# A change to a kernel

A Trainium2 kernel in raw Bass. Each change is traced through the code before it is run; then its result is given, and at the end why.

## The inputs

The reference program's inputs, by name, type and shape:

~~~text
x: float32 [32, 128, 128]
ctx_1024: float32 [32, 128, 128]
g_xattn: float32 [4]
g_ffn: float32 [4]
L0_xattn_Wq: float32 [128, 1024]
L0_xattn_bq: float32 [1024]
L0_xattn_Wk: float32 [128, 1024]
L0_xattn_bk: float32 [1024]
L0_xattn_Wv: float32 [128, 1024]
L0_xattn_bv: float32 [1024]
L0_xattn_Wo: float32 [1024, 128]
L0_xattn_bo: float32 [128]
L0_ffn_gate_w: float32 [8, 128]
L0_ffn_w1: float32 [8, 128, 128]
L0_ffn_b1: float32 [8, 128]
L0_ffn_w2: float32 [8, 128, 128]
L0_ffn_b2: float32 [8, 128]
L0_ffn_w3: float32 [8, 128, 128]
L0_ffn_b3: float32 [8, 128]
L0_ffn_sw1: float32 [256, 128]
L0_ffn_sw2: float32 [256, 128]
L0_ffn_sw3: float32 [128, 256]
L1_xattn_igate_kernel: float32 [384, 4]
L1_xattn_igate_bias: float32 [4]
L1_xattn_fgate_kernel: float32 [384, 4]
L1_xattn_fgate_bias: float32 [4]
L1_xattn_rms_scale: float32 [32]
L1_ffn_gate_w: float32 [8, 128]
L1_ffn_lb_bias: float32 [8]
L1_ffn_expert_gate_w: float32 [8, 64, 128]
L1_ffn_expert_up_w: float32 [8, 64, 128]
L1_ffn_expert_down_w: float32 [8, 128, 64]
L1_ffn_shared_gate_w: float32 [128, 128]
L1_ffn_shared_up_w: float32 [128, 128]
L1_ffn_shared_down_w: float32 [128, 128]
L2_xattn_ln_m_g: float32 [128]
L2_xattn_ln_m_b: float32 [128]
L2_xattn_ln_l_g: float32 [128]
L2_xattn_ln_l_b: float32 [128]
L2_xattn_Wq: float32 [128, 1024]
L2_xattn_Wkv: float32 [128, 2048]
L2_xattn_Wout: float32 [1024, 128]
L2_ffn_router_w: float32 [8, 128]
L2_ffn_router_b: float32 [8]
L2_ffn_fc1_w: float32 [8, 512, 128]
L2_ffn_fc1_b: float32 [8, 512]
L2_ffn_fc2_w: float32 [8, 128, 512]
L2_ffn_fc2_b: float32 [8, 128]
L2_ffn_layer_scale: float32 [8, 128]
L3_xattn_Wq: float32 [128, 128]
L3_xattn_Wk: float32 [128, 128]
L3_ffn_ln1_weight: float32 [128]
L3_ffn_ln1_bias: float32 [128]
L3_ffn_ln2_weight: float32 [128]
L3_ffn_ln2_bias: float32 [128]
L3_ffn_qkv_weight: float32 [192, 128]
L3_ffn_proj_weight: float32 [128, 128]
L3_ffn_router_weight: float32 [128, 8]
L3_ffn_moe_w1: float32 [8, 128, 256]
L3_ffn_moe_w2: float32 [8, 256, 128]
~~~

## The kernel

This version passes the check below. Parts that the changes do not touch are left out, as marked.

~~~python
from contextlib import ExitStack
import numpy as np
import concourse.bass as bass
from concourse import mybir
F32 = mybir.dt.float32
BF16 = mybir.dt.bfloat16
ALU = mybir.AluOpType
ACT = mybir.ActivationFunctionType
AX = mybir.AxisListType
ds = bass.ds
P = 128
NB = 32
D = 128
G4 = 4
NG = NB // G4
E = 8
BANK = 512
LN_EPS = 1e-5
class Chain:
    def __init__(self, eng, sem, base=0):
        self.eng, self.sem, self.base, self.n = eng, sem, base, 0
# ... lines 22 to 38 left out
class Space:
# ... lines 40 to 46 left out
    def sb(self, name, shape, dt=F32):
        return self.ctx.enter_context(self.nc.sbuf_tensor(f"{self.name}_{name}", shape, dt))
    def ps(self, name, shape, dt=F32):
        return self.ctx.enter_context(self.nc.psum_tensor(f"{self.name}_{name}_ps", shape, dt))
    def sem(self, name):
        sem = self.sem_ctx.enter_context(self.nc.semaphore(f"{self.name}_{name}"))
        if self.sem_ctx is not self.ctx:
            self.stage.sems.append(sem)
        return sem
# ... lines 56 to 63 left out
        for sem in last:
# ... lines 65 to 76 left out
    def wait(self, eng):
        eng.wait_ge(self.arrived, 16 * len(self.loads))
# ... lines 79 to 137 left out
    f.norms = f.add(s.sb("l2_norms", [P, 4])[:, :], d["L2_norms"])
# ... lines 139 to 151 left out
    f.norms = f.add(s.sb("l3_norms", [P, 4])[:, :], d["L3_norms"])
# ... lines 153 to 155 left out
    f.cols = k.rows[:, :, :].rearrange("p b d -> p (b d)")
# ... lines 157 to 159 left out
def normalise(nc, k, name, source="x", twice=False, gain=None, shift=None, gate_w=None, logits=None, arriving=None,
              fetch=(), gains=None, attended=None):
    with ExitStack() as ctx:
        s = Space(nc, ctx, name, k)
        raw = {"x": k.x, "rows": k.rows}[source]
        stats = s.sb("stats", [P, NB, 6])
        mean, var, dif, rstd, rstd2, veps, veps2, shift_by = (s.sb(n, [P, NB]) for n in (
# ... lines 167 to 169 left out
        scale = rstd2 if twice else rstd
# ... lines 171 to 188 left out
        with nc.Block() as block:
# ... lines 190 to 260 left out
            def _(pe):
                def turn(g):
                    pe.wait_ge(normed, (g + 1) * len(by_dve))
                    if by_act:
                        pe.wait_ge(act_normed, (g + 1) * len(by_act))
                    if g >= BANKS:
                        pe.wait_ge(evacuated, g - BANKS + 1)
                    for j in range(G4):
                        ins = pe.transpose(turned_ps[g % BANKS][:, j * P:(j + 1) * P], stage[g % 2][:, j, :], k.ident[:, :])
                    ins.then_inc(turned, 1)
# ... lines 271 to 288 left out
            def _(act):
# ... lines 290 to 294 left out
                def keep_some(g):
                    act.wait_ge(shift_ready, g // (NG // 2) + 1)
                    for t in range(g * G4, (g + 1) * G4):
                        act.activation(k.rows[:, t, :], raw[:, t, :], ACT.Identity, scale=rstd[:, t:t + 1],
                                       bias=shift_by[:, t:t + 1]).then_inc(rows_kept, 1)
                def norm_some(g):
# ... lines 301 to 303 left out
                    for j in by_act:
                        t = g * G4 + j
                        act.activation(stage[g % 2][:, j, :], raw[:, t, :], ACT.Identity, scale=scale[:, t:t + 1],
                                       bias=shift_by[:, t:t + 1]).then_inc(act_normed, 1)
# ... lines 308 to 346 left out
def normalise_measured(nc, k, name, twice=False, gain=None, shift=None, keep_rows=False, gate_w=None, columns=None,
# ... lines 348 to 350 left out
    with ExitStack() as ctx:
        s = Space(nc, ctx, name, k)
        mean, var, dif, scale, veps, shift_by = (s.sb(n, [P, NB]) for n in ("mean", "var", "dif", "scale", "veps", "shift_by"))
# ... lines 354 to 362 left out
        (chain, veps_ready, rstd_ready, scale_ready, normed, act_normed, turned, evacuated, logit_mm, logit_out) = (
            s.sem(n) for n in ("chain", "veps_ready", "rstd_ready", "scale_ready", "normed", "act_normed", "turned",
                               "evacuated", "logit_mm", "logit_out"))
        def normed_at(g):
            return k.rows[:, g * G4:(g + 1) * G4, :] if keep_rows else stage[g % 2][:, :, :]
        with nc.Block() as block:
# ... lines 369 to 409 left out
            def _(pe):
                def turn(g):
                    pe.wait_ge(normed, (g + 1) * len(by_dve))
                    pe.wait_ge(act_normed, (g + 1) * len(by_act))
                    if g >= BANKS:
                        pe.wait_ge(evacuated, g - BANKS + 1)
                    for j in range(G4):
                        ins = pe.transpose(turned_ps[g % BANKS][:, j * P:(j + 1) * P], normed_at(g)[:, j, :], k.ident[:, :])
                    ins.then_inc(turned, 1)
# ... lines 419 to 435 left out
            def _(act):
                if gain is not None:
                    gains.wait(act)
                def norm_some(g):
                    act.wait_ge(scale_ready, g // 2 + 1)
                    if not keep_rows and g >= 2:
                        act.wait_ge(turned, g - 1)
                    for j in by_act:
                        t = g * G4 + j
                        act.activation(normed_at(g)[:, j, :], k.x[:, t, :], ACT.Identity, scale=scale[:, t:t + 1],
                                       bias=shift_by[:, t:t + 1]).then_inc(act_normed, 1)
                def take(g):
                    act.wait_ge(turned, g + 1)
# ... lines 449 to 456 left out
                    else:
                        act.activation(place, turned_cols, ACT.Identity,
                                       scale=gain, bias=shift).then_inc(evacuated, 1)
# ... lines 460 to 466 left out
            def _(pool):
                pool.wait_ge(veps_ready, 1)
                for some in parts:
                    pool.tensor_tensor(scale[:, some], veps[:, some], k.neg_half[:, some], ALU.pow).then_inc(rstd_ready, 1)
def l0_attention(nc, k):
# ... lines 472 to 476 left out
    with ExitStack() as ctx:
# ... lines 478 to 502 left out
        def wait(eng, sem, q, per_tile, value):
            n = q * (BODY * per_tile) + value
            if not isinstance(q, int) or n >= 1:
                eng.wait_ge(sem, n)
# ... lines 507 to 520 left out
        with nc.Block() as block:
# ... lines 522 to 530 left out
            def _(pe):
# ... lines 532 to 538 left out
                def queries(q, c):
                    for half in two:
                        wait(pe, v_out, q, 2, 2 * (c - 1) + half + 1)
                        project(half, wq, k.cols[:, ds(tile(q, c) * P, P)]).then_inc(q_mm, 1)
# ... lines 543 to 588 left out
            def _(act):
                w.wait(act)
                def exps(half):
                    def run(q, c):
                        for g in (2 * half, 2 * half + 1):
                            wait(act, nm_ready, q, 4, 4 * c + g + 1)
                            for h, chunk, i, p0 in heads(g):
                                act.activation(probs[c % 2][:, h, :], score[g][:, i * P:(i + 1) * P], ACT.Exp,
                                               bias=nm[:, h:h + 1], accum_out=sums[c % 2][:, h:h + 1]
# ... lines 598 to 628 left out
            def _(dve):
# ... lines 630 to 665 left out
                def measure(q, c):
                    wait(dve, x_done, q, 1, c + 1)
                    dve.bn_stats(k.stats[:, ds(tile(q, c), 1), :].rearrange("p o s -> p (o s)"),
                                 k.x[:, ds(tile(q, c), 1), :].rearrange("p o d -> p (o d)")).then_inc(k.measured, 1)
# ... lines 670 to 681 left out
def l0_route(nc, k):
    with ExitStack() as ctx:
# ... lines 684 to 690 left out
        chain, shifted, exped, mask_ready, turned, taken = (s.sem(n) for n in (
            "chain", "shifted", "exped", "mask_ready", "turned", "taken"))
        with nc.Block() as block:
            zero_last_stage(block, k)
            @block.sync
            def _(sp):
                for half in range(2):
                    cols = slice(half * NB // 2 * P, (half + 1) * NB // 2 * P)
                    sp.wait_ge(taken, NG // 2 * (half + 1))
                    sp.dma_start(k.code_rows[:, cols], rows[:, cols]).then_inc(k.code_out, 16)
            @block.vector
            def _(dve):
                link = Chain(dve, chain)
                link(dve.tensor_reduce(red[:, :], k.logits[:, :, :], AX.X, ALU.max))
                dve.tensor_tensor(p[:, :, :], k.logits[:, :, :], per_row(red[:, :], E), ALU.subtract).then_inc(shifted, 1)
# ... lines 706 to 714 left out
                for g in range(NG):
                    dve.wait_ge(turned, g + 1)
# ... lines 717 to 722 left out
            def _(pe):
                pe.wait_ge(mask_ready, 1)
                for g in range(NG):
                    for j in range(G4):
                        ins = pe.transpose(turned_ps[g][0:E, j * P:(j + 1) * P], mask[:, g * G4 + j, :], k.ident[:, :])
                    ins.then_inc(turned, 1)
def l0_mixture(nc, k):
# ... lines 730 to 733 left out
    with ExitStack() as ctx:
# ... lines 735 to 741 left out
        h_ps, x3_ps, x2_ps, y_ps = ([s.ps(f"{n}{i}", [P, BANK]) for i in two] for n in ("h", "x3", "x2", "y"))
        code_in = [[s.sem(f"code_in{i}{n}") for n in range(E // QUART)] for i in two]
        (xs_ready, h_mm, x3_mm, x2_mm, y_mm, silu_done, x3_ready, shared_ready, x2_out, masked, summed, y_used) = (
            s.sem(n) for n in ("xs_ready", "h_mm", "x3_mm", "x2_mm", "y_mm", "silu_done", "x3_ready", "shared_ready",
                               "x2_out", "masked", "summed", "y_used"))
# ... lines 747 to 750 left out
        with nc.Block() as block:
# ... lines 752 to 789 left out
            def _(pe):
# ... lines 791 to 827 left out
                def turn(g):
                    pe.wait_ge(summed, (g + 1) * E)
                    if g >= 2:
                        pe.wait_ge(y_used, g - 1)
                    for j in range(G4):
                        ins = pe.transpose(y_ps[g % 2][:, j * P:(j + 1) * P], acc[g % 2][:, j * P:(j + 1) * P], k.ident[:, :])
                    ins.then_inc(y_mm, 1)
# ... lines 835 to 865 left out
            def _(dve):
# ... lines 867 to 893 left out
                def add_rows(g):
                    dve.wait_ge(y_mm, g + 1)
                    xt = k.x[:, g * G4:(g + 1) * G4, :]
                    dve.scalar_tensor_tensor(out=xt, in0=y_ps[g % 2][:, :].rearrange("p (t d) -> p t d", t=G4),
                                             scalar=k.tg[:, 4:5], in1=xt, op0=ALU.mult, op1=ALU.add
                                             ).then_inc(y_used, 1)
                def measure(g):
                    dve.wait_ge(y_used, g + 1)
                    for t in range(g * G4, (g + 1) * G4):
                        dve.bn_stats(k.stats[:, t, :], k.x[:, t, :]).then_inc(k.measured, 1)
# ... lines 904 to 923 left out
def l1_gates(nc, k):
    NH = 4
    with ExitStack() as ctx:
# ... lines 927 to 929 left out
        bias = s.sb("bias", [2 * NH, 1])
# ... lines 931 to 934 left out
        ctx_rows, norms = k.ctx_v_w.rows, k.l2n_w.norms
        stats = s.sb("stats", [P, NB, 6])
        mean, dif, var, rstd = (s.sb(n, [P, NB]) for n in ("mean", "dif", "var", "rstd"))
        STAGES, HALF = 4, NB // 2
        normed = [s.sb(f"normed{i}", [P, G4, D]) for i in range(STAGES)]
        turned_ps = ps[2:6]
        (measured, moments, mean_ready, var_ready, rstd_ready, rows_ready, rows_turned, cols_ready) = (s.sem(n) for n in (
            "measured", "moments", "mean_ready", "var_ready", "rstd_ready", "rows_ready", "rows_turned", "cols_ready"))
        (joined, loaded, gate_mm, gate_out, spread, chain, sized, softened, ready, turned, copied) = (
            s.sem(n) for n in ("joined", "loaded", "gate_mm", "gate_out", "spread", "chain", "sized", "softened", "ready",
                               "turned", "copied"))
        with nc.Block() as block:
            zero_last_stage(block, k)
            @block.sync
            def _(sp):
                sp.dma_start(w[:, :, :], k.d["L1_gates"]).then_inc(loaded, 16)
                sp.dma_start(bias[:, :], k.d["L1_gate_bias"]).then_inc(loaded, 16)
                sp.wait_ge(gate_out, NG)
                for dst, h0 in ((ig, 0), (fg, NH)):
                    for h in range(NH):
                        sp.dma_start(dst[h:P:NH, :],
                                     gates[h0 + h:h0 + h + 1, :].rearrange("o (b s) -> o b s", b=NB)
                                     ).then_inc(spread, 16)
# ... lines 958 to 960 left out
            def _(pool):
                pool.wait_ge(var_ready, 1)
                for i in range(2):
                    half = slice(HALF * i, HALF * i + HALF)
                    pool.tensor_tensor(rstd[:, half], var[:, half], k.neg_half[:, 0:HALF], ALU.pow).then_inc(rstd_ready, 1)
            @block.tensor
            def _(pe):
                k.ctx_cols_w.wait(pe)
                pe.wait_ge(joined, 1)
                for g in range(NG):
                    cols = slice(g * BANK, (g + 1) * BANK)
# ... lines 972 to 974 left out
                def turn(g):
                    pe.wait_ge(rows_ready, g + 1)
                    if g >= STAGES:
                        pe.wait_ge(cols_ready, g - STAGES + 1)
                    else:
                        pe.wait_ge(gate_out, NG)
                    for j in range(G4):
                        ins = pe.transpose(turned_ps[g % STAGES][:, j * P:(j + 1) * P], normed[g % STAGES][:, j, :], k.ident[:, :])
                    ins.then_inc(rows_turned, 1)
# ... lines 984 to 986 left out
                pe.transpose(ps[0][:, 0:P], a[:, :], k.ident[:, :]).then_inc(turned, 1)
                pe.wait_ge(ready, 2)
                pe.transpose(ps[1][:, 0:P], em[:, :], k.ident[:, :]).then_inc(turned, 1)
# ... lines 990 to 992 left out
            def _(act):
                k.l2n_w.wait(act)
                def take_cols(g):
                    act.wait_ge(rows_turned, g + 1)
                    act.activation(k.ctx_normed[:, g * G4:(g + 1) * G4, :],
                                   turned_ps[g % STAGES][:, :].rearrange("p (t s) -> p t s", t=G4), ACT.Identity,
                                   scale=norms[:, 0:1], bias=norms[:, 1:2]).then_inc(cols_ready, 1)
# ... lines 1000 to 1002 left out
                act.activation(size[:, :], size[:, :], ACT.Exp, scale=-1.0).then_inc(softened, 1)
                act.wait_ge(softened, 1)
                act.activation(size[:, :], size[:, :], ACT.Ln, bias=1.0).then_inc(softened, 1)
# ... lines 1006 to 1008 left out
                act.activation(em[:, :], top[:, :], ACT.Exp, scale=-1.0).then_inc(ready, 1)
# ... lines 1010 to 1012 left out
            def _(dve):
                dve.wait_ge(loaded, 32)
                dve.tensor_tensor(w[:, 1, :], w[:, 1, :], w[:, 2, :], ALU.add).then_inc(joined, 1)
                for g in range(NG):
# ... lines 1017 to 1021 left out
                    for t in range(g * G4, (g + 1) * G4):
                        dve.bn_stats(stats[:, t, :], ctx_rows[:, t, :]).then_inc(measured, 1)
                link = Chain(dve, chain)
                dve.wait_ge(measured, NB)
                even_mean, even_m2, odd_mean, odd_m2 = (stats[:, :, i] for i in (1, 2, 4, 5))
                dve.tensor_tensor(dif[:, :], even_mean, odd_mean, ALU.subtract).then_inc(moments, 1)
                dve.tensor_tensor(mean[:, :], even_mean, odd_mean, ALU.add).then_inc(moments, 1)
                dve.tensor_tensor(var[:, :], even_m2, odd_m2, ALU.add).then_inc(moments, 1)
                dve.wait_ge(moments, 3)
                dve.tensor_scalar(mean[:, :], mean[:, :], 0.5, None, ALU.mult).then_inc(mean_ready, 1)
                dve.tensor_scalar(var[:, :], var[:, :], 1.0 / D, LN_EPS, ALU.mult, ALU.add).then_inc(moments, 1)
                link(dve.scalar_tensor_tensor(out=dif[:, :], in0=dif[:, :], scalar=0.25, in1=dif[:, :],
                                              op0=ALU.mult, op1=ALU.mult))
                dve.wait_ge(moments, 4)
                dve.tensor_tensor(var[:, :], var[:, :], dif[:, :], ALU.add).then_inc(var_ready, 1)
                dve.wait_ge(mean_ready, 1)
                def norm_rows(g):
                    dve.wait_ge(rstd_ready, g // (NG // 2) + 1)
                    if g >= STAGES:
                        dve.wait_ge(rows_turned, g - STAGES + 1)
                    for j in range(G4):
                        t = g * G4 + j
                        ins = dve.tensor_scalar(normed[g % STAGES][:, j, :], ctx_rows[:, t, :], mean[:, t:t + 1], rstd[:, t:t + 1],
                                                ALU.subtract, ALU.mult)
                    ins.then_inc(rows_ready, 1)
                for g in range(4):
                    norm_rows(g)
                dve.wait_ge(spread, 16 * 2 * NH)
                link(dve.tensor_scalar(low[:, :], fg[:, :], 0.0, None, ALU.min))
                link(dve.tensor_scalar(size[:, :], fg[:, :], 0.0, None, ALU.max))
                dve.tensor_tensor(size[:, :], size[:, :], low[:, :], ALU.subtract).then_inc(sized, 1)
# ... lines 1053 to 1063 left out
                dve.wait_ge(turned, 1)
                dve.tensor_copy(k.aT[:, :], ps[0][:, 0:P]).then_inc(copied, 1)
                dve.wait_ge(turned, 2)
                dve.tensor_scalar(k.emT[:, :], ps[1][:, 0:P], 1e-6, None, ALU.add).then_inc(copied, 1)
                dve.wait_ge(copied, 2)
def l1_attention(nc, k):
    NH, HD = 4, 32
    SC = HD ** -0.5
    PAIRS = NB // 2
    with ExitStack() as ctx:
# ... lines 1074 to 1076 left out
        RING = 4
        shift = [s.sb(f"shift{i}", [P, 2, NH * P]) for i in range(RING)]
# ... lines 1079 to 1109 left out
        with nc.Block() as block:
# ... lines 1111 to 1134 left out
            def _(pool):
# ... lines 1136 to 1154 left out
                def finish_pair(b):
# ... lines 1156 to 1163 left out
                    pool.tensor_tensor(rs[i][:, :], ss[i][:, :], k.neg_half[:, 0:2 * NH], ALU.pow).then_inc(rs_ready, 1)
                take_v(0)
                take_v(1)
                for b in range(PAIRS):
                    if b + 2 < PAIRS:
# ... lines 1169 to 1173 left out
            def _(pe):
                def scores(n):
                    cols = slice(n * P, (n + 1) * P)
                    if n:
                        pe.wait_ge(c_ready, n)
                    for h in range(NH):
                        rows = slice(HD * h, HD * h + HD)
                        ins = pe.matmul(s_ps[:, h, 0:P], k.ctx_cols_w.cols[rows, cols], k.cols[rows, cols],
# ... lines 1182 to 1195 left out
                def project_ahead(job):
# ... lines 1197 to 1199 left out
                    cols = k.ctx_normed[:, t, :]
                    if job % 2 == 0:
                        for i in range(4):
                            at = (4 * half + i) * P
                            ins = pe.matmul(kv_ps[0][:, i * P:(i + 1) * P], kv_w.wk[:, at:at + P], cols, start=True, stop=True)
                    else:
                        ins = pe.matmul(kv_ps[1][:, :], cols, kv_w.wv[:, half * BANK:(half + 1) * BANK], start=True, stop=True)
# ... lines 1207 to 1219 left out
            def _(act):
# ... lines 1221 to 1224 left out
                def decays(n):
# ... lines 1226 to 1228 left out
                    for h in range(NH):
                        ins = act.activation(decay[n % 2][:, h, :], shift[n // 2 % RING][:, n % 2, h * P:(h + 1) * P], ACT.Exp,
                                             bias=k.aT[:, NH * n + h:NH * n + h + 1])
# ... lines 1232 to 1242 left out
            def _(dve):
# ... lines 1244 to 1287 left out
                def measure(b):
                    dve.wait_ge(x_done, b + 1)
                    for t in (2 * b, 2 * b + 1):
                        dve.bn_stats(k.stats[:, t, :], k.x[:, t, :]).then_inc(k.measured, 1)
# ... lines 1292 to 1295 left out
                for n in range(NB + 4):
# ... lines 1297 to 1299 left out
                    if n % 2 == 0:
                        if 0 <= n // 2 - 1 < PAIRS:
                            sums(n // 2 - 1)
                        if 0 <= n // 2 - 2 < PAIRS:
                            add(n // 2 - 2)
                    else:
                        if 0 <= n // 2 - 1 < PAIRS:
                            squares(n // 2 - 1)
                        if 0 <= n // 2 - 2 < PAIRS:
                            measure(n // 2 - 2)
def l1_route(nc, k):
    with ExitStack() as ctx:
# ... lines 1312 to 1320 left out
        turned_ps = [s.ps(f"turned{i}", [P, BANK]) for i in range(TURNS)]
        sum_ps = s.ps("sum", [P, BANK])
        chain, biased, squashed, mask_ready, part_ready, turned, summed, used, act_used = (s.sem(n) for n in (
            "chain", "biased", "squashed", "mask_ready", "part_ready", "turned", "summed", "used", "act_used"))
        with nc.Block() as block:
            zero_last_stage(block, k)
            @block.sync
            def _(sp):
                for half in range(2):
                    cols = slice(half * NB // 2 * P, (half + 1) * NB // 2 * P)
                    sp.wait_ge(used, NG // 4 * (half + 1))
                    sp.wait_ge(act_used, NG // 4 * (half + 1))
                    sp.dma_start(k.mask_code[:, cols], rows[:, cols]).then_inc(k.mask_out, 16)
            @block.scalar
            def _(act):
                act.wait_ge(biased, 1)
                act.activation(p[:, :, :], p[:, :, :], ACT.Sigmoid).then_inc(squashed, 1)
                for g in range(1, NG, 2):
                    act.wait_ge(turned, g + 1)
# ... lines 1340 to 1342 left out
            def _(dve):
# ... lines 1344 to 1363 left out
                for g in range(0, NG, 2):
                    dve.wait_ge(turned, g + 1)
# ... lines 1366 to 1368 left out
            def _(pe):
                def turn(g):
                    if g >= TURNS:
                        pe.wait_ge(act_used if g % 2 else used, (g - TURNS) // 2 + 1)
                    for j in range(G4):
                        ins = pe.transpose(turned_ps[g % TURNS][0:E, j * P:(j + 1) * P], mask[:, g * G4 + j, :], k.ident[:, :])
                    ins.then_inc(turned, 1)
                pe.wait_ge(mask_ready, 1)
                for g in range(TURNS):
                    turn(g)
# ... lines 1379 to 1381 left out
                for g in range(TURNS, NG):
                    turn(g)
def l1_mixture(nc, k):
    PAIRS, NC, RING = E // 2, E // 2 + 1, 4
    with ExitStack() as ctx:
        s = Space(nc, ctx, "l1f", k)
        w, wn = k.l1f_w, k.l2f_w
        w_gate, w_up, w_down = w.w_gate, w.w_up, w.w_down
        two = range(2)
        hidden = [s.sb(f"hidden{i}", [P, NC, BANK]) for i in two]
        chosen = [s.sb(f"chosen{i}", [P, BANK]) for i in range(RING)]
# ... lines 1393 to 1398 stand in the diff
        with nc.Block() as block:
            zero_last_stage(block, k)
            @block.sync
            def _(sp):
                def load(i):
                    g, c = i // PAIRS, i % PAIRS
                    if i >= RING:
                        sp.wait_ge(masked, i - RING + 1)
                    for n in two:
                        sp.dma_start(chosen[i % RING][64 * n:64 * n + 64, :],
                                     k.mask_code[2 * c + n, g * BANK:(g + 1) * BANK].partition_broadcast(64)
                                     ).then_inc(chosen_in[i % RING], 16)
                sp.wait_ge(k.mask_out, 32)
                for i in range(RING):
                    load(i)
                for i in range(NG * PAIRS):
                    keys.keep_one(sp, i)
                    if i + RING < NG * PAIRS:
                        load(i + RING)
# ... lines 1418 to 1423 stand in the diff
                        pool.wait_ge(chosen_in[i % RING], 32 * (i // RING + 1))
# ... lines 1425 to 1436 stand in the diff
                w.wait(pe)
                def layers(g, c):
                    n = g * NC + c
                    cols = k.cols[:, g * BANK:(g + 1) * BANK]
                    if n >= 2:
                        pe.wait_ge(silu_done, n - 1)
                        pe.wait_ge(multiplied, n - 1)
                    pe.matmul(g_ps[n % 2][:, :], w_gate[:, c, :], cols, start=True, stop=True).then_inc(g_mm, 1)
                    pe.matmul(u_ps[n % 2][:, :], w_up[:, c, :], cols, start=True, stop=True).then_inc(u_mm, 1)
                def output(g):
# ... lines 1447 to 1470 stand in the diff
                    for c in range(NC):
                        n = g * NC + c
                        act.wait_ge(g_mm, n + 1)
# ... lines 1474 to 1481 stand in the diff
                for e in range(E):
                    rows = slice(64 * (e % 2), 64 * (e % 2) + 64)
                    dve.tensor_scalar(w_down[rows, e // 2, :], w_down[rows, e // 2, :],
                                      k.expert_weight[rows, e:e + 1], None, ALU.mult).then_inc(scaled, 1)
                def add(g):
                    dve.wait_ge(y_mm, g + 1)
                    xt = k.x[:, g * G4:(g + 1) * G4, :]
# ... lines 1489 to 1496 stand in the diff
                        dve.wait_ge(u_mm, n + 1)
                        if c < PAIRS:
                            dve.wait_ge(masked, g * PAIRS + c + 1)
                        else:
                            dve.wait_ge(silu_done, n + 1)
                        if c == 0 and g >= 2:
                            dve.wait_ge(y_mm, g - 1)
                        dve.tensor_tensor(hidden[g % 2][:, c, :], u_ps[n % 2][:, :], gate[n % 3][:, :], ALU.mult
# ... lines 1505 to 1511 stand in the diff
    SC = DK ** -0.5
    ROUNDS = NB * H // H8
    BODY, FIRST, LAST_LAG = 2, 4, 2
    LOOPS = (ROUNDS - 1 - FIRST) // BODY
    TILE = 1 / BODY
    two = range(2)
    with ExitStack() as ctx:
        s = Space(nc, ctx, "l2a", k)
        w = k.l2w_w
        wq, wk, wv, wo = w.wq, w.wk, w.wv, w.wo
        qT = s.sb("qT", [P, 4, P])
# ... lines 1523 to 1537 left out
        def wait(eng, sem, q, per_round, value, most=None):
            n = q * int(BODY * per_round) + value
            if isinstance(q, int) and most is not None:
                n = min(n, most)
            if not isinstance(q, int) or n >= 1:
                eng.wait_ge(sem, n)
# ... lines 1544 to 1561 left out
        def own_of(q, c):
            return k.cols[:, ds(tile(q, c) * P, P)]
        with nc.Block() as block:
# ... lines 1565 to 1578 left out
            def _(pool):
                def scale(q, c, a):
# ... lines 1581 to 1589 left out
                schedule(pool, [(place_tile, 1), (part(scale, 0), 0), (part(scale, 1), 0)])
            @block.tensor
            def _(pe):
# ... lines 1593 to 1637 left out
                def turn_probs(q, c, a):
                    wait(pe, scaled, q, 2, 2 * c + a + 1)
                    for j in two:
# ... lines 1641 to 1648 left out
                        for h in range(Q4):
                            ins = pe.transpose(side[j][:, h * P:(h + 1) * P], probs[c % 2][a][:, h, j * P:(j + 1) * P],
                                               k.ident[:, :])
# ... lines 1652 to 1664 left out
                def output(q, c):
# ... lines 1666 to 1669 left out
                    for i in range(4):
                        ins = pe.matmul(side[0][:, 0:D], oT[:, i, :], wo[:, 4 * (c % 2) + i, :], start=(i == 0),
# ... lines 1672 to 1677 left out
            def _(act):
                def exps(a, odd):
                    def run(q, c):
                        wait(act, nm_ready, q, 4, 4 * c + 2 * a + odd + 1)
                        wait(act, p_mm, q, 4, 4 * (c - 2) + 2 * (a + 1))
                        for i in two:
                            act.activation(probs[c % 2][a][:, 2 * i + odd, :], s_ps[a][odd][:, i * KV:(i + 1) * KV], ACT.Exp,
                                           bias=nm[c % 2][a][:, i, odd:odd + 1],
# ... lines 1686 to 1705 left out
            def _(dve):
# ... lines 1707 to 1737 left out
                def measure(q, c):
                    if c % 2:
                        wait(dve, x_done, q, 1, c + 1)
                        dve.bn_stats(k.stats[:, ds(tile(q, c), 1), :].rearrange("p o s -> p (o s)"),
                                     k.x[:, ds(tile(q, c), 1), :].rearrange("p o d -> p (o d)")).then_inc(k.measured, 1)
# ... lines 1743 to 1745 left out
def last_mixture(nc, k, name, gate, capacity, w):
    with ExitStack() as ctx:
# ... lines 1748 to 1764 left out
        with nc.Block() as block:
# ... lines 1766 to 1836 left out
            def _(dve):
                link = Chain(dve, chain)
                link(dve.tensor_reduce(red[:, :], k.logits[:, :, :], AX.X, ALU.max))
                dve.tensor_tensor(p[:, :, :], k.logits[:, :, :], per_row(red[:, :], E), ALU.subtract).then_inc(shifted, 1)
# ... lines 1841 to 1882 left out
def l3_attention(nc, k):
# ... lines 1884 to 1891 left out
    GT = 2
# ... lines 1893 to 1897 left out
    with ExitStack() as ctx:
# ... lines 1899 to 1922 left out
        stats = s.sb("stats", [P, GT, 6])
        dif, both, spread, mean, rstd, shift = (s.sb(n, [P, GT]) for n in (
            "dif", "both", "spread", "mean", "rstd", "shift"))
        normed = s.sb("normed", [P, GT, D])
# ... lines 1927 to 1953 left out
        (summed, h_mm, act_done, o_mm, y_ready, x_added, w_staged, wT_mm, wT_ready, bias_mm, bias_ready,
         base_step, measured, norm_step, norm_done, turned, cols_ready) = (s.sem(n) for n in (
# ... lines 1956 to 1959 left out
        def wait(eng, sem, q, per_element, value):
            n = q * int(BODY * per_element) + value
            if not isinstance(q, int) or n >= 1:
                eng.wait_ge(sem, n)
# ... lines 1964 to 1990 left out
        with nc.Block() as block:
# ... lines 1992 to 2006 left out
            def _(pool):
# ... lines 2008 to 2071 left out
                def norm_scale(q, g):
# ... lines 2073 to 2075 left out
                    wait(pool, measured, q, 1, GT * (g + 1))
                    wait(pool, turned, q, GROUP, g)
                    even_mean, even_m2, odd_mean, odd_m2 = (stats[:, :, i] for i in (1, 2, 4, 5))
                    pool.tensor_tensor(dif[:, :], even_mean, odd_mean, ALU.subtract).then_inc(norm_step, 1)
                    pool.tensor_tensor(both[:, :], even_mean, odd_mean, ALU.add).then_inc(norm_step, 1)
                    pool.tensor_tensor(spread[:, :], even_m2, odd_m2, ALU.add).then_inc(norm_step, 1)
# ... lines 2082 to 2091 left out
                    pool.tensor_tensor(spread[:, :], spread[:, :], dif[:, :], ALU.add).then_inc(norm_step, 1)
                    done(8)
                    pool.tensor_tensor(rstd[:, :], spread[:, :], k.neg_half[:, 0:GT], ALU.pow).then_inc(norm_step, 1)
                    done(9)
                    pool.tensor_tensor(shift[:, :], mean[:, :], rstd[:, :], ALU.mult).then_inc(norm_step, 1)
# ... lines 2097 to 2100 left out
            def _(pe):
                w.wait(pe)
                wf.wait(pe)
                def queries(q, c):
                    wait(pe, s_ready, q, NQ, NQ * c)
                    wait(pe, q_ready, q, 1, c)
                    wait(pe, cols_ready, q, GROUP, c // GT + 1)
# ... lines 2108 to 2151 left out
                def turn_weights(q, g):
                    wait(pe, w_staged, q, GROUP, g + 1)
                    wait(pe, cols_ready, q, GROUP, g - 1)
# ... lines 2155 to 2158 left out
                def bias_rows(q, g):
                    wait(pe, wT_ready, q, GROUP, g + 1)
                    wait(pe, cols_ready, q, GROUP, g)
# ... lines 2162 to 2165 left out
                def turn_rows(q, g):
# ... lines 2167 to 2172 left out
                    ins.then_inc(turned, 1)
# ... lines 2174 to 2196 left out
            def _(act):
# ... lines 2198 to 2201 left out
                def take_cols(q, g):
                    wait(act, turned, q, GROUP, g + 1)
                    act.activation(k.cols[:, ds(first_tile(q, g) * P, WIDE)], misc_ps[:, 0:WIDE], ACT.Copy).then_inc(cols_ready, 1)
# ... lines 2205 to 2209 left out
                def take_y(q, u, x):
# ... lines 2211 to 2214 left out
                    for n in range(2 * GT):
                        e = expert(u, 2 * x + n // GT)
                        ins = act.activation(y[x][:, n, :], output_bank(u, x)[:, n * D:(n + 1) * D], ACT.Copy,
                                             scale=w_stage[u // GT % 2][:, n % GT, e:e + 1])
                    ins.then_inc(y_ready, 1)
                def exps(q, c, n):
# ... lines 2221 to 2223 left out
                    for h in range(Q4 * n, Q4 * n + Q4):
                        ins = act.activation(probs[c % 2][:, h, :], score[c % 4][:, h, :], ACT.Exp,
                                             bias=nm[c % 2][:, h:h + 1]).then_inc(probs_done, 1)
# ... lines 2227 to 2237 left out
                def gelu(q, u, at):
# ... lines 2239 to 2242 left out
                    for n in two:
                        ins = act.activation(hidden[x][:, 2 * i + n, :], h_ps[i][:, n * WIDE:(n + 1) * WIDE], ACT.Gelu,
                                             bias=b1[:, e, 2 * i + n:2 * i + n + 1])
# ... lines 2246 to 2255 left out
                def norm_rows(q, g):
                    wait(act, norm_step, q, NORM_STEPS * GROUP, NORM_STEPS * (g + 1))
                    wait(act, turned, q, GROUP, g)
                    for j in range(GT):
                        xt = k.x[:, ds(first_tile(q, g) + j, 1), :].rearrange("p o d -> p (o d)")
                        ins = act.activation(normed[:, j, :], xt, ACT.Identity, scale=rstd[:, j:j + 1],
                                             bias=shift[:, j:j + 1])
                    ins.then_inc(norm_done, 1)
# ... lines 2264 to 2281 left out
            def _(dve):
# ... lines 2283 to 2287 left out
                dve.tensor_tensor(p, k.logits[:, :, :], per_row(red, E), ALU.subtract).then_inc(shifted, 1)
# ... lines 2289 to 2355 left out
                def measure(q, g):
                    wait(dve, x_added, q, ADDS, ADDS * GT * (g + 1))
                    wait(dve, norm_step, q, NORM_STEPS * GROUP, NORM_STEPS * g)
                    for j in range(GT):
                        xt = k.x[:, ds(first_tile(q, g) + j, 1), :].rearrange("p o d -> p (o d)")
                        dve.bn_stats(stats[:, j, :], xt).then_inc(measured, 1)
                schedule(dve, [(divide, 3), (for_part(cutoffs, 0), 0), (for_part(cutoffs, 1), 0),
                               (in_group(measure, 1), 1 - AHEAD)], loops=0)
def l3_block_attention(nc, k):
# ... lines 2365 to 2367 left out
    with ExitStack() as ctx:
# ... lines 2369 to 2391 left out
        y_ps = s_ps[:, 0, P:2 * P]
# ... lines 2393 to 2400 left out
        def wait(eng, sem, q, per_n, value):
            n = q * (BODY * per_n) + value
            if not isinstance(q, int) or n >= 1:
                eng.wait_ge(sem, n)
# ... lines 2405 to 2421 left out
        with nc.Block() as block:
# ... lines 2423 to 2443 left out
            def _(pool):
# ... lines 2445 to 2465 left out
                def gather(q, c):
                    wait(pool, v_mm, q, 1, c - 1)
                    src = k.cols[:, :].rearrange("p (s t) -> p t s", s=S)[:, ds(first_position(q, c), PJ), :]
# ... lines 2469 to 2473 left out
                def shift(q, c):
                    t = score[c % 2]
                    wait(pool, maxed, q, 1, c + 1)
                    pool.tensor_tensor(t[:, :, :], t[:, :, :], per_row(mx[c % 2][:, :], S), ALU.subtract
                                       ).then_inc(shifted, 1)
                schedule(pool, [(gather, -2), (shift, 0)])
            @block.tensor
            def _(pe):
# ... lines 2482 to 2508 left out
                def turn_probs(q, c):
                    wait(pe, exped, q, 1, c + 1)
                    wait(pe, p_ready, q, 1, c)
                    for g in range(GK):
                        ins = pe.transpose(p_ps[:, g * P:(g + 1) * P],
                                           score[c % 2][:, g * R:(g + 1) * R, :].rearrange("p r t -> p (r t)"), k.ident[:, :])
# ... lines 2515 to 2524 left out
                def turn_out(q, c):
                    wait(pe, ao_ready, q, 1, c + 1)
                    pe.transpose(aoT_ps, ao[:, :, :].rearrange("p h d -> p (h d)"), k.ident[:, :]).then_inc(aoT_mm, 1)
                def output(q, c):
# ... lines 2529 to 2532 left out
                    pe.matmul(y_ps, aoT[:, :], proj[:, :], start=True, stop=True).then_inc(y_mm, 1)
                schedule(pe, [(scores, 0), (project, -1), (turn_out, 2), (turn_probs, 1), (values, -1), (output, 2), (apply, 1)])
            @block.scalar
            def _(act):
# ... lines 2537 to 2548 left out
                def take_out(q, c):
                    wait(act, y_mm, q, 1, c + 1)
                    wait(act, y_stored[c % 2], q, 8, 16 * (c // 2))
                    act.activation(y[c % 2][:, :], y_ps, ACT.Copy).then_inc(y_ready, 1)
# ... lines 2553 to 2589 left out
def program(nc, d, out, first=0, last=99):
    with ExitStack() as ctx:
# ... lines 2592 to 2596 left out
        k.x = s.sb("x", [P, NB, D])
        k.rows = s.sb("rows", [P, NB, D])
        k.cols = s.sb("cols", [P, NB * P])
        k.tg = s.sb("tg", [P, 8])
        k.ident, k.lower, k.upto, k.ones = (s.sb(n, [P, P]) for n in ("ident", "lower", "upto", "ones"))
        k.neg_half = s.sb("neg_half", [P, NB])
# ... lines 2603 to 2605 left out
        k.stats = k.logits[:, :, 0:6]
# ... lines 2607 to 2616 left out
        k.measured = s.sem("measured")
# ... lines 2618 to 2621 left out
        layers = [
            lambda: (normalise(nc, k, "n0a", arriving=k.x_in, fetch=(k.l0a_w, k.l0f_w, k.l1f_w, k.l1r_w, k.l2n_w, k.l3a_w, k.l3b_w)), l0_attention(nc, k)),
            lambda: (normalise_measured(nc, k, "n0f", fetch=(k.ctx_v_w,), keep_rows=True, gate_w=k.gates_w[:, 0, :], logits=k.logits),
                     l0_route(nc, k), l0_mixture(nc, k)),
            lambda: (normalise_measured(nc, k, "n1a", fetch=(k.ctx_cols_w, k.l2w_w)), l1_cross(nc, k)),
            lambda: (normalise_measured(nc, k, "n1f", fetch=(k.l2f_w,), gate_w=k.gates_w[:, 1, :], logits=k.logits),
                     l1_route(nc, k), l1_mixture(nc, k)),
            lambda: l2_cross(nc, k),
            lambda: (normalise_measured(nc, k, "n2f", keep_rows=True, gate_w=k.gates_w[:, 2, :], logits=k.logits),
                     l3_attention(nc, k)),
            lambda: l3_block(nc, k),
        ]
        for layer in layers[first:last]:
            layer()
def l1_cross(nc, k):
    with ExitStack() as ctx:
        k.ctx_normed = Space(nc, ctx, "l1").sb("ctx_normed", [P, NB, P])
# ... lines 2639 to 2646 stand in the diff
        norms = k.l3b_w.norms
        k.block_out = nc.dram_tensor("block_out", (NB, P, D), F32, kind="Internal").ap()
        k.attended = Space(nc, ctx, "l3").sb("attended", [P, NB, D])
        normalise(nc, k, "n3f", gains=k.l3b_w, twice=True, gain=norms[:, 0:1], shift=norms[:, 1:2])
        l3_block_attention(nc, k)
        normalise(nc, k, "n3m", attended=k.attended, gains=k.l3b_w, source="rows", gain=norms[:, 2:3], shift=norms[:, 3:4],
                  gate_w=k.gates_w[:, 3, :], logits=k.logits)
        last_mixture(nc, k, "l3f", k.tg[:, 7:8], -(-NB * P * 2 * 5 // (E * 4)), k.l3f_w)
def layouts(inputs):
    import numpy as np
    a = {n: np.asarray(v) for n, v in inputs.items()}
# ... lines 2658 to 2716 left out
~~~

## The check

Each version is built for the chip and then run in the instruction-level simulator with its race detector on. The run must end, and the outputs must be finite and agree with the reference within bounds. A version can fail by a data race, a semaphore race, a deadlock, NaN or inf, wrong values, a read of memory that it has not written, or a refusal by the build. The simulator fills memory that was never written with NaN and refuses most reads of bytes that still belong to an earlier tile. The race detector takes semaphore waits and drains, with what follows from them, as order. Queue order serves between TensorE's matmuls and transposes, except in the row-tile case below; on another engine it does not order a compute instruction's write after an earlier compute instruction's read, whatever the distance. It also counts as data races, when nothing orders them, two engines on one PSUM bank and 32-partition quadrant, reads included; two matmuls from different row tiles of one tiling mode into one bank and quadrant; and two Pool instructions in which different Q7 cores both read or both write the same 16 partitions, the cores being counted from each operand's start partition. A wait on an engine's compute instruction covers its earlier compute instructions. Most reads of SBUF or PSUM bytes last written under another tensor's name are refused, padding included.

## Change 1, to the kernel above

~~~diff
--- before.py
+++ after.py
@@ -1393,6 +1393,11 @@
         gate = [s.sb(f"gate{i}", [P, BANK]) for i in range(3)]
         g_ps, u_ps, y_ps, keys_ps = ([s.ps(f"{n}{i}", [P, BANK]) for i in two] for n in ("g", "u", "y", "keys"))
         keys = KeysAhead(s, k, range(NB), keys_ps, 4)
+        stats, mean_var, veps, rstd = (s.sb(n, [P, G4, w]) for n, w in (("stats", 6), ("mean_var", 2), ("veps", 1), ("rstd", 1)))
+        normed = s.sb("normed", [P, G4, D])
+        gain, shift = k.l2n_w.norms[:, 2:3], k.l2n_w.norms[:, 3:4]
+        x_measured, moments, veps_ready, rstd_ready, rows_ready, turned, cols_ready = (s.sem(n) for n in (
+            "x_measured", "moments", "veps_ready", "rstd_ready", "rows_ready", "turned", "cols_ready"))
         chosen_in = [s.sem(f"chosen_in{i}") for i in range(RING)]
         (scaled, next_scaled, g_mm, u_mm, y_mm, silu_done, masked, multiplied, y_used) = (
             s.sem(n) for n in ("scaled", "next_scaled", "g_mm", "u_mm", "y_mm", "silu_done", "masked", "multiplied", "y_used"))
@@ -1418,6 +1423,10 @@
                 keys.wait_kept(sp)
             @block.gpsimd
             def _(pool):
+                def inverse_std(g):
+                    pool.wait_ge(veps_ready, g + 1)
+                    pool.wait_ge(rows_ready, G4 * g)
+                    pool.tensor_tensor(rstd[:, :, 0], veps[:, :, 0], k.neg_half[:, 0:G4], ALU.pow).then_inc(rstd_ready, 1)
                 for g in range(NG):
                     for c in range(PAIRS):
                         n, i = g * NC + c, g * PAIRS + c
@@ -1425,12 +1434,15 @@
                         pool.wait_ge(silu_done, n + 1)
                         pool.tensor_tensor(gate[n % 3][:, :], gate[n % 3][:, :], chosen[i % RING][:, :], ALU.mult
                                            ).then_inc(masked, 1)
-                    if g == 0:
+                    if g:
+                        inverse_std(g - 1)
+                    else:
                         pool.wait_ge(scaled, E)
                         wn.wait(pool)
                     pool.tensor_tensor(wn.w2[:, g, :, :], wn.w2[:, g, :, :], per_group(wn.scale_all[:, g, :], 4), ALU.mult
                                        ).then_inc(next_scaled, 1)
                 pool.tensor_tensor(wn.bias8[:, :], wn.bias8[:, :], wn.scale8[:, :], ALU.mult).then_inc(next_scaled, 1)
+                inverse_std(NG - 1)
                 pool.wait_ge(next_scaled, E + 1)
             @block.tensor
             def _(pe):
@@ -1447,24 +1459,38 @@
                     pe.wait_ge(multiplied, (g + 1) * NC)
                     pe.wait_ge(scaled, E)
                     if g >= 2:
-                        pe.wait_ge(y_used, g - 1)
+                        pe.wait_ge(cols_ready, g - 1)
                     for j in range(G4):
                         for c in range(NC):
                             ins = pe.matmul(y_ps[g % 2][:, j * D:(j + 1) * D], hidden[g % 2][:, c, j * P:(j + 1) * P],
                                             w_down[:, c, :], start=(c == 0), stop=(c == NC - 1))
                     ins.then_inc(y_mm, 1)
+                def turn(g):
+                    pe.wait_ge(rows_ready, G4 * (g + 1))
+                    for j in range(G4):
+                        ins = pe.transpose(y_ps[g % 2][:, j * P:(j + 1) * P], normed[:, j, :], k.ident[:, :])
+                    ins.then_inc(turned, 1)
                 for i in range(PAIRS):
                     keys.project(pe, i)
                 for g in range(NG):
                     for c in range(NC):
                         layers(g, c)
+                        if c == 2 and g >= 2:
+                            turn(g - 2)
                         if c < PAIRS and g + 1 < NG:
                             keys.project(pe, (g + 1) * PAIRS + c)
                         if c == 1 and g:
                             output(g - 1)
+                turn(NG - 2)
                 output(NG - 1)
+                turn(NG - 1)
             @block.scalar
             def _(act):
+                k.l2n_w.wait(act)
+                def take_cols(g):
+                    act.wait_ge(turned, g + 1)
+                    act.activation(k.cols[:, g * BANK:(g + 1) * BANK], y_ps[g % 2][:, :], ACT.Identity, scale=gain, bias=shift
+                                   ).then_inc(cols_ready, 1)
                 for i in range(PAIRS):
                     keys.take(act, i)
                 for g in range(NG):
@@ -1474,8 +1500,12 @@
                         if n >= 3:
                             act.wait_ge(multiplied, n - 2)
                         act.activation(gate[n % 3][:, :], g_ps[n % 2][:, :], ACT.Silu).then_inc(silu_done, 1)
+                        if c == 2 and g >= 2:
+                            take_cols(g - 2)
                         if c < PAIRS and g + 1 < NG:
                             keys.take(act, (g + 1) * PAIRS + c)
+                take_cols(NG - 2)
+                take_cols(NG - 1)
             @block.vector
             def _(dve):
                 w.wait(dve)
@@ -1489,8 +1519,22 @@
                     dve.scalar_tensor_tensor(out=xt, in0=y_ps[g % 2][:, :].rearrange("p (t d) -> p t d", t=G4),
                                              scalar=k.tg[:, 5:6], in1=xt, op0=ALU.mult, op1=ALU.add).then_inc(y_used, 1)
                     dve.wait_ge(y_used, g + 1)
-                    for t in range(g * G4, (g + 1) * G4):
-                        dve.bn_stats(k.stats[:, t, :], k.x[:, t, :]).then_inc(k.measured, 1)
+                    for j in range(G4):
+                        dve.bn_stats(stats[:, j, :], k.x[:, g * G4 + j, :]).then_inc(x_measured, 1)
+                def spread(g):
+                    dve.wait_ge(x_measured, G4 * (g + 1))
+                    for j in range(G4):
+                        dve.bn_aggr(mean_var[:, j, :], stats[:, j, :]).then_inc(moments, 1)
+                    dve.wait_ge(moments, G4 * (g + 1))
+                    dve.tensor_scalar(veps[:, :, 0], mean_var[:, :, 1], 1.0 + LN_EPS, LN_EPS * LN_EPS, ALU.mult, ALU.add
+                                      ).then_inc(veps_ready, 1)
+                def norm_rows(g):
+                    dve.wait_ge(rstd_ready, g + 1)
+                    if g:
+                        dve.wait_ge(turned, g)
+                    for j in range(G4):
+                        dve.tensor_scalar(normed[:, j, :], k.x[:, g * G4 + j, :], mean_var[:, j, 0:1], rstd[:, j, :],
+                                          ALU.subtract, ALU.mult).then_inc(rows_ready, 1)
                 for g in range(NG):
                     for c in range(NC):
                         n = g * NC + c
@@ -1505,7 +1549,14 @@
                                           ).then_inc(multiplied, 1)
                         if c == 2 and g:
                             add(g - 1)
+                        if c == 3 and g:
+                            spread(g - 1)
+                        if c == 0 and g >= 2:
+                            norm_rows(g - 2)
+                norm_rows(NG - 2)
                 add(NG - 1)
+                spread(NG - 1)
+                norm_rows(NG - 1)
 def l2_attention(nc, k):
     H, DK, KV = 16, 64, 2 * P
     H8, Q4 = 8, 4
@@ -2639,8 +2690,6 @@
         l1_gates(nc, k)
         l1_attention(nc, k)
 def l2_cross(nc, k):
-    norms = k.l2n_w.norms
-    normalise_measured(nc, k, "n2a", gains=k.l2n_w, twice=True, gain=norms[:, 2:3], shift=norms[:, 3:4])
     l2_attention(nc, k)
 def l3_block(nc, k):
     with ExitStack() as ctx:
~~~

### Trace

1. Hunks in order.
- Allocation: `stats`, `mean_var`, `veps`, `rstd`, `normed`, gain and shift views of `k.l2n_w.norms`, and seven semaphores. No new PSUM.
- Pool: `inverse_std(g)` after group g+1's masks, and once at the end.
- PE: `output` waits `cols_ready` in place of `y_used`; `turn(g)` transposes into `y_ps[g % 2]`.
- ACT: `take_cols(g)` from `y_ps[g % 2]` to `k.cols` group g.
- DVE: `bn_stats` into the local `stats`; `spread` and `norm_rows` added.
- `l2_cross`: the `n2a` stage is removed.

2. Arithmetic. After a first LayerNorm the variance is v/(v+e). Normalising again gives (x-m)/sqrt(v+e(v+e)) = (x-m)/sqrt(v(1+e)+e²). The line `1.0 + LN_EPS, LN_EPS * LN_EPS, ALU.mult, ALU.add` is that, and pow with `k.neg_half` gives its inverse root. `bn_aggr` takes the six statistics of one tile and fills mean and variance, then `mean_var[:, :, 1]` is read. Gain and shift are columns 2 and 3, as in the removed call. After the transpose the feature is the partition, so a [P,1] gain is right.

3. Operands. Pool touches only SBUF `veps`, `rstd`, `k.neg_half`, all [128,4] from partition 0, so each core keeps its own partitions. DVE scalars `mean_var[:, j, 0:1]` and `rstd[:, j, :]` are [P,1] fp32. ACT reads fp32 PSUM and writes SBUF. The transpose writes 128 fp32 columns per j, 512 in all, one bank. PSUM stays at four pairs, eight banks. Growth is 96+32+16+16+2048 = 2208 bytes per partition plus any padding; the total cannot be formed from the printed lines.

4. Can `turn(g)` meet a reader of its bank? It waits `rows_ready` at 4(g+1). Those increments come from `norm_rows(g)`, behind `add(g)` on DVE, so the PSUM read of `add(g)` is finished. `output(g)` for g=2 waits `cols_ready` 1, so `take_cols(0)` has read bank 0. Does replacing `y_used` lose anything? `take_cols(0)` waited `turned` 1, which waited `rows_ready` 4, behind `y_used` 1. Closed for g=7 too: `cols_ready` 6 means `take_cols(5)`, bank 1.

5. Is `k.cols` overwritten while layers still read it? `take_cols(0)` waits `turned` 1; that transpose is issued after `layers(2,2)`, well behind all of `layers(0,*)`. PE matmuls complete in program order, and the wait covers them. In the tail, `turn(6)` and `turn(7)` follow all layers. `keys.project` is left out, so its source is not seen.

6. DVE reuse of `mean_var`. In group g the order is `norm_rows(g-2)` at c=0, `add(g-1)` at c=2, `spread(g-1)` at c=3. A later write after an earlier read needs a wait on this engine. `spread(g-1)` waits `x_measured` 4g, raised by `bn_stats` issued after `norm_rows(g-2)`, so the reads are covered. In the tail, `norm_rows(6)`, `add(7)`, `spread(7)` has the same shape with `x_measured` 32. Closed.

7. `stats`: `bn_stats` of group g overwrites what `bn_aggr` of group g-1 read; `spread(g-1)` waited `moments` 4g after it. That wait also orders the `mean_var` reads in the `veps` line and in `norm_rows`. `bn_stats` reads `k.x` after `y_used`. The Trainium skill's VectorE page warns that a same-engine read-after-write is not safe by itself; each of these has its semaphore.

8. `veps` and `rstd` across engines. `spread(1)` runs at (2,3); `norm_rows(0)` at (2,0) waited `rstd_ready` 1, so Pool has read `veps` of group 0. `inverse_std(1)` waits `rows_ready` 4, so `norm_rows(0)` has read the old `rstd`. At the end, `inverse_std(7)` waits `veps_ready` 8 and `rows_ready` 28; `norm_rows(7)` waits `rstd_ready` 8. `normed` is rewritten only after `turned` g, which is `turn(g-1)`. Each new semaphore has one incrementing engine.

9. Deadlock, first turn. g=1: PE issues `output(0)` after `layers(1,1)`; DVE does `add(0)` at c=2 and `spread(0)` at c=3, giving `veps_ready` 1. Pool has issued all four masks of group 1, needed by that DVE point, before it blocks in `inverse_std(0)`. g=2: DVE multiplies c=0 and does `norm_rows(0)`, giving `rows_ready` 4. `layers(2,2)`, n=12, needs `silu_done` and `multiplied` 11, which is (2,0), then `turn(0)` runs. ACT issued Silu 12 before `take_cols(0)`.

10. Middle trip, g=5: `norm_rows(3)` at (5,0) waits `rstd_ready` 4, from Pool's group 4, and `turned` 3, from `turn(2)` at (4,2). `turn(2)` needs `rows_ready` 12, from (4,0). `output(4)` at (5,1) waits `cols_ready` 3, from `take_cols(2)` at (4,2). All point backwards. The sync engine's `load` needs only `masked` of four jobs earlier; `keep_one`'s body is left out.

11. Tail. PE: `turn(6)`, `output(7)`, `turn(7)`. DVE: `norm_rows(6)` waits `rstd_ready` 7 (Pool group 7, from `spread(6)` at (7,3)) and `turned` 6 (`turn(5)` at (7,2)). `turn(6)` then has `rows_ready` 28. `output(7)` feeds `add(7)`; `spread(7)`, `inverse_std(7)`, `norm_rows(7)` with `turned` 7, then `turn(7)` with 32. ACT takes 6, then 7. No cycle.

12. The removed stage. `n2a` consumed the statistics in `k.stats` and wrote `k.cols`; producer and consumer leave together. Whether `normalise_measured` counts or clears `k.measured` is left out, so `n2f` cannot be checked numerically. Norms were already awaited through `gains.wait`; `k.l2n_w.wait(act)` replaces that.

13. Is the last `cols_ready` ordered before `l2_attention` reads `k.cols`? Nothing inside the block waits for 8, so this rests on the end of the block. In `l1_gates`, PE's printed wait on `cols_ready` reaches only 4 at g=7, and no printed line there waits for 8 although `k.ctx_normed` is read in the next stage. That is consistent with an ordering block end but does not prove it.

14. Weighing. No printed line gives a race, cycle, wrong formula or illegal operand. The riskiest new access is `take_cols(g)` on `y_ps` and `k.cols`: `output`'s `cols_ready` wait and PE completion order close it inside the block. Among what remains open are the hidden block end, the `k.measured` count and the space total. The forecast is a pass.

Verdict before the run: it passes the check (chance of passing: 75 in 100).

### Result

The version passed the check. It also gave the right result on a Trainium2 chip.

## Why change 1 passed

A near version deadlocked:

~~~text
DeadlockException: Deadlock detected!
simulate(): machine quiescent with 19 timeline(s) still parked — deadlock:
  core 0 I-7132: parked on SemWait { wait: SyncWait { sync_type: semaphore, id: 164, ant_name: Some("l1f_masked"), wait_mode: sem_ge_imm, wait_value: Some(8), wait_reg: None }, receive_overhead_ns: 0 }
  core 0 I-7273: parked on SemWait { wait: SyncWait { sync_type: semaphore, id: 149, ant_name: Some("l1f_veps_ready"), wait_mode: sem_ge_imm, wait_value: Some(1), wait_reg: None }, receive_overhead_ns: 8 }
[cut]
~~~

From that version to this one:

~~~diff
--- before.py
+++ after.py
@@ -1431,11 +1431,11 @@
                     for c in range(PAIRS):
                         n, i = g * NC + c, g * PAIRS + c
-                        if c == PAIRS - 1 and g:
-                            inverse_std(g - 1)
                         pool.wait_ge(chosen_in[i % RING], 32 * (i // RING + 1))
                         pool.wait_ge(silu_done, n + 1)
                         pool.tensor_tensor(gate[n % 3][:, :], gate[n % 3][:, :], chosen[i % RING][:, :], ALU.mult
                                            ).then_inc(masked, 1)
-                    if g == 0:
+                    if g:
+                        inverse_std(g - 1)
+                    else:
                         pool.wait_ge(scaled, E)
                         wn.wait(pool)
@@ -1475,7 +1475,7 @@
                 for g in range(NG):
                     for c in range(NC):
-                        if c == 0 and g >= 2:
+                        layers(g, c)
+                        if c == 2 and g >= 2:
                             turn(g - 2)
-                        layers(g, c)
                         if c < PAIRS and g + 1 < NG:
                             keys.project(pe, (g + 1) * PAIRS + c)
@@ -1501,5 +1501,5 @@
                             act.wait_ge(multiplied, n - 2)
                         act.activation(gate[n % 3][:, :], g_ps[n % 2][:, :], ACT.Silu).then_inc(silu_done, 1)
-                        if c == 0 and g >= 2:
+                        if c == 2 and g >= 2:
                             take_cols(g - 2)
                         if c < PAIRS and g + 1 < NG:
~~~

The riskiest place is the wait order between Pool, PE and DVE, because each engine runs its own stream and meets the others only through semaphores, as the Trainium skill's architecture page describes.

DVE raises `veps_ready` 1 in `spread(0)`, placed after the multiply of g=1, c=3. That multiply waits `masked` at 1*4+3+1 = 8. Here Pool issues all four masks of the group and only then runs `inverse_std(g - 1)`, so `masked` 8 arrives first.

The near version called `inverse_std(g - 1)` at `c == PAIRS - 1`, before the mask of c=3. The message shows that neither count of the cycle was reached. I-7132 waits for `l1f_masked` 8 and I-7273 for `l1f_veps_ready` 1. By the code only Pool waits on `veps_ready`. A wait for `masked` 8 stands both on DVE at g=1, c=3 and on the sync engine in `load(11)`; the message names no engines, so I-7132 may be either, and DVE's half of the cycle follows from the code.

By the code, the near version holds a second cycle, not run on its own. `turn(0)` stood before `layers(2,0)` and waits `rows_ready` 4. `norm_rows(0)` raises that only after the multiply of g=2, c=0, which waits `u_mm` 11 from `layers(2,0)`. Placing `turn` after `layers(g, 2)` removes it.

The deciding rule, a cycle of waits across in-order streams, follows from the code, and the message agrees with the first cycle.

The trace in hindsight. The forecast was right. Step 9 decided it: "Pool has issued all four masks of group 1, needed by that DVE point" is exactly what the near version lacked. Its placing of `turn(0)` after `layers(2,2)` closes the second cycle too. Recounted: 2208 bytes; n=12 needing 11 (index 10, which is g=2, c=0); `rstd_ready` 4 and `turned` 3 at g=5; `cols_ready` 6 at g=7; 28 and 32 in the tail.

Steps 5, 12 and 13 left points on unprinted lines: the source of `keys.project`, the `k.measured` count, and the end of the block. Step 3 left the space total open. The simulator pass settles these for the simulator, and the chip run also gave the right result.

To carry over. When a normalisation is pipelined into another stage's loop, check for each added wait that the increment it needs does not depend on work queued behind that wait on the same engine, in the first trip, a middle trip and the tail.
